# A change to a kernel

A Trainium2 kernel in raw Bass for eight cores. Each change is traced through the code before it is run; then its result is given, and at the end why.

## The inputs

The reference program's inputs, by name, type and shape, before any split over the cores:

~~~text
L0_attn_hidden_states: float32 [4, 2048, 2048]
L0_attn_Wq: float32 [2048, 2048]
L0_attn_bq: float32 [2048]
L0_attn_Wk: float32 [512, 2048]
L0_attn_bk: float32 [512]
L0_attn_Wv: float32 [512, 2048]
L0_attn_bv: float32 [512]
L0_attn_Wo: float32 [2048, 2048]
L0_ffn_down_w: float32 [2048, 1024]
L0_ffn_down_b: float32 [1024]
L0_ffn_up_w: float32 [1024, 2048]
L0_ffn_up_b: float32 [2048]
L0_ffn_router_w: float32 [2048, 8]
L0_ffn_router_b: float32 [8]
L0_ffn_shared_w1: float32 [1024, 1024]
L0_ffn_shared_b1: float32 [1024]
L0_ffn_shared_w2: float32 [1024, 1024]
L0_ffn_shared_b2: float32 [1024]
L0_ffn_core_w: float32 [2048, 2048]
L0_ffn_core_b: float32 [2048]
L0_ffn_e0_w1: float32 [1024, 1024]
L0_ffn_e0_b1: float32 [1024]
L0_ffn_e0_w2: float32 [1024, 1024]
L0_ffn_e0_b2: float32 [1024]
L0_ffn_e1_w1: float32 [1024, 2048]
L0_ffn_e1_b1: float32 [2048]
L0_ffn_e1_w2: float32 [2048, 1024]
L0_ffn_e1_b2: float32 [1024]
L0_ffn_e2_w1: float32 [1024, 3072]
L0_ffn_e2_b1: float32 [3072]
L0_ffn_e2_w2: float32 [3072, 1024]
L0_ffn_e2_b2: float32 [1024]
L0_ffn_e3_w1: float32 [1024, 4096]
L0_ffn_e3_b1: float32 [4096]
L0_ffn_e3_w2: float32 [4096, 1024]
L0_ffn_e3_b2: float32 [1024]
L0_ffn_e4_w1: float32 [1024, 1024]
L0_ffn_e4_b1: float32 [1024]
L0_ffn_e4_w2: float32 [1024, 1024]
L0_ffn_e4_b2: float32 [1024]
L0_ffn_e5_w1: float32 [1024, 2048]
L0_ffn_e5_b1: float32 [2048]
L0_ffn_e5_w2: float32 [2048, 1024]
L0_ffn_e5_b2: float32 [1024]
L0_ffn_e6_w1: float32 [1024, 3072]
L0_ffn_e6_b1: float32 [3072]
L0_ffn_e6_w2: float32 [3072, 1024]
L0_ffn_e6_b2: float32 [1024]
L0_ffn_e7_w1: float32 [1024, 4096]
L0_ffn_e7_b1: float32 [4096]
L0_ffn_e7_w2: float32 [4096, 1024]
L0_ffn_e7_b2: float32 [1024]
~~~

## The kernel

This version passes the check below. Parts that the changes do not touch are left out, as marked.

~~~python
import numpy as np
import ml_dtypes
import concourse.bass as bass
import concourse.mybir as mybir
from concourse.bass_utils import run_bass_kernel_spmd
F32 = mybir.dt.float32
BF16 = mybir.dt.bfloat16
I32 = mybir.dt.int32
AF = mybir.ActivationFunctionType
ALU = mybir.AluOpType
AX = mybir.AxisListType
HID = 2048
T = 1024
L = 1024
NE = 8
HE = [1024, 2048, 3072, 4096, 1024, 2048, 3072, 4096]
NCH = [h // 128 for h in HE]
CH_BASE = np.cumsum([0] + NCH).tolist()
NCH_TOT = sum(NCH)
# ... lines 20 to 26 stand in the diff
EX0 = 17
SW2 = EX0 + 2 * NG
UP0 = SW2 + 1
NBLK = UP0 + 2
# ... lines 31 to 34 left out
class Lane:
# ... lines 36 to 39 left out
    def after(self, *toks):
        for tok in toks:
            if tok is None:
                continue
            c, val = tok
            if self.seen.get(id(c), 0) >= val:
                continue
            self.seen[id(c)] = val
            self.q.append(lambda eng, h=c.h, val=val: eng.wait_ge(h, val))
    def do(self, fn, *toks):
        self.after(*toks)
        self.q.append(fn)
    def step(self, fn, *toks):
        self.after(*toks)
        c = self.count
        c.v += 1
        self.q.append(lambda eng, h=c.h: fn(eng).then_inc(h, 1))
        return (c, c.v)
    def dma(self, c, out, in_, *toks):
        self.after(*toks)
        c.v += 16
        self.q.append(lambda eng, h=c.h: eng.dma_start(out, in_).then_inc(h, 16))
        return (c, c.v)
    def branch(self, count):
# ... lines 64 to 75 stand in the diff
    def run(self, eng):
        for it in self.q:
            it(eng)
def build_nc():
    C = CAP
    nc = bass.Bass("TRN2", target_bir_lowering=False,
                   detect_race_conditions=False)
    def din(name, shape, dt=F32):
        return nc.dram_tensor(name, list(shape), dt, kind="ExternalInput")
    wts = din("wts", (NBLK, 4, 128, 2048))
# ... lines 86 to 88 left out
    bv_b = din("bv_b", (128, 512))
    down_b_t = din("down_b_t", (128, 8))
    up_b_t = din("up_b_t", (128, 16))
    core_b_t = din("core_b_t", (128, 16))
    b1_t = din("b1_t", (128, NCH_TOT + 8))
# ... lines 94 to 105 stand in the diff
        return stx.enter_context(nc.sbuf_tensor(name, list(shape), dt))
    def cnt(name):
        return Count(stx.enter_context(nc.semaphore(name)))
    bank = [stx.enter_context(nc.psum_tensor(f"bk{i}", [128, 512], F32))
            for i in range(8)]
    bankh = [b.bitcast(BF16) for b in bank]
    rA = sb("rA", (128, 16384), F32)
    rB = sb("rB", (128, 8192), F32)
    rC = sb("rC", (128, 8192), F32)
    rD = sb("rD", (128, 4096), F32)
    rE = sb("rE", (128, 4096), F32)
    rS = sb("rS", (128, 4096), F32)
    ms = sb("ms", (128, 6144), F32)
    smx = sb("smx", (128, 528), F32)
    def hv(t):
        return t[:].bitcast(BF16)
    slot = {
# ... lines 123 to 128 left out
    cin = {k: [cnt(f"c{k}_{q}") for q in range(4)] for k in slot}
    bqs = sb("bqs", (128, 16), F32)
    dbs = sb("dbs", (128, 8), F32)
    ubs = sb("ubs", (128, 16), F32)
    cbs = sb("cbs", (128, 16), F32)
# ... lines 134 to 153 stand in the diff
    kvaug = hv(smx)[:, 0:520]
    ksel = hv(smx)[:, 520:776]
    rws = smx[:, 0:512]
    def msl(a, n=512):
        return ms[:, a:a + n]
    cPE, cAC, cDV, cPO = cnt("cPE"), cnt("cAC"), cnt("cDV"), cnt("cPO")
    c_ld = cnt("c_ld")
    c_zf = cnt("c_zf")
# ... lines 162 to 166 left out
    c_ys = [cnt(f"c_ys{i}") for i in range(4)]
    c_ga = [cnt(f"c_ga{i}") for i in range(2)]
    c_rr = cnt("c_rr")
    c_out = cnt("c_out")
    pe, ac, dv, po, sp = Lane(cPE), Lane(cAC), Lane(cDV), Lane(cPO), Lane(None)
    def load(name, blk, *free):
        po.after(*free)
        return [po.dma(cin[name][q], slot[name][:, q * 2048:(q + 1) * 2048],
                       wts.ap()[blk, q]) for q in range(4)]
    bfree = [None] * 8
    def mm(o, lt, r, a, z, skip=False):
        return lambda e: e.matmul(o, lt, r, start=a, stop=z,
                                  skip_group_check=skip)
    def tp(o, i, idn):
        return lambda e: e.transpose(o, i, idn)
    def act(o, i, f, bias=None, scale=None):
        kw = {}
        if bias is not None:
            kw["bias"] = bias
        if scale is not None:
            kw["scale"] = scale
        return lambda e: e.activation(o, i, f, **kw)
    def tt(o, a, b, op):
        return lambda e: e.tensor_tensor(o, a, b, op)
    def ts(o, a, s1, s2, o1, o2=None):
        if o2 is None:
            return lambda e: e.tensor_scalar(o, a, s1, None, o1)
        return lambda e: e.tensor_scalar(o, a, s1, s2, o1, o2)
    def stt(o, a, s, b, o1, o2):
        return lambda e: e.scalar_tensor_tensor(o, a, s, b, o1, o2)
    def cp(o, i):
        return lambda e: e.tensor_copy(o, i)
    def mset(o, val):
        return lambda e: e.memset(o, val)
    wk, xb, wv = [], [[], [], [], []], []
    for q in range(4):
        cs = slice(q * 2048, (q + 1) * 2048)
        wk.append(po.dma(cin["D"][q], slot["D"][:, cs], wts.ap()[0, q]))
# ... lines 205 to 211 left out
    bkb, bvb = msl(0), msl(512)
    for s_, d_ in [(bk_b, bkb), (bv_b, bvb), (bq_t, bqs[:]), (down_b_t, dbs[:]),
                   (up_b_t, ubs[:]), (core_b_t, cbs[:]), (b1_t, b1s[:]),
                   (rb_b, rbb[:]), (cst_f, cf[:]), (cst_h, ch[:])]:
# ... lines 216 to 229 stand in the diff
        "p (s g c) -> p s g c", g=4, c=130)[:, :, :, 128:130]
    t_one = dv.step(mset(ones4d, 1.0))
    t1 = [msl(1024), msl(1536)]
    t2 = [msl(2048), msl(2560)]
# ... lines 234 to 238 left out
    def kv_evict(s, kb, vb, tk, tv):
        i = s % 2
        ring_free = t_kv[s - 8] if s >= 8 else None
        dv.after(t_ld)
        a = dv.step(tt(t1[i], bank[kb][:], bkb, ALU.add), tk)
        bfree[kb] = a
# ... lines 245 to 251 left out
        bfree[vb] = v
# ... lines 253 to 284 left out
    t_x2done = tvs[3]
# ... lines 286 to 289 left out
    for n, b in enumerate((3, 0, 1)):
        pe.after(*xb[b])
        for s4 in range(4):
            s = 4 + 4 * n + s4
            kb = 2 * (s % 3)
            toks = []
# ... lines 296 to 303 left out
            kv_evict(s, kb, kb + 1, toks[0], toks[1])
            while kv_next <= s - 3:
                kv_state(kv_next)
                kv_next += 1
# ... lines 308 to 319 stand in the diff
    wq[3] = load("C1", WQ0 + 3)
    wq[1] = load("A2", WQ0 + 1, t_x2done)
    wq[2] = load("A3", WQ0 + 2, t_x3done)
    OS = ["D", "E", "S", "B0"]
# ... lines 324 to 327 left out
    at = lambda th, h: slot[f"C{th}"][:, h * 512:(h + 1) * 512]
    rdn = [ms[0:48, 5120:5376].bitcast(BF16), ms[0:48, 5376:5632].bitcast(BF16)]
    rcp = ms[0:16, 5632:6144]
    bcs = [msl(0), msl(512)]
# ... lines 332 to 342 left out
        bfree[6] = bfree[7] = c
# ... lines 344 to 349 left out
    def den_mm(th, h):
# ... lines 351 to 353 left out
        f = mm(bank[6 + th][0:16, :], ksel[:, h * 16:h * 16 + 16], sq(th, h),
               h == 0, h == 15)
        return pe.step(f)
    def rden(th, tok):
        a = dv.step(ts(rcp, bank[6 + th][0:16, :], EPS_ATTN, None, ALU.add), tok)
        bfree[6 + th] = a
        b = dv.step(lambda e: e.reciprocal(rcp, rcp), a)
        c = dv.step(cp(rdn[th][0:16, :], rcp), b)
        t_rd[th] = dv.step(tt(rdn[th][32:48, :], rcp, rdn[th][0:16, :],
                              ALU.subtract), c)
    def attn_head(th, h):
        b = pe.step(mm(bank[5][:], sel[:, h * 128:(h + 1) * 128], rdn[th],
                       True, True), t_rd[th], t_sel, bfree[5])
        n = pe.step(mm(bank[4][:], kvaug[:, (h // 4) * 130:(h // 4) * 130 + 128],
# ... lines 368 to 375 stand in the diff
    t1_tok = [None, None]
    q_last = [None] * 4
    nq = 0
    for th in range(2):
        for f_ in range(16):
            bi = nq % 3
            i = nq % 2
            blk = f_ // 4
# ... lines 384 to 429 left out
    y1 = lambda th, oc: rA[:, th * 8192 + oc * 512:th * 8192 + oc * 512 + 512]
    x2b = lambda th, oc: slot[f"B{1 - th}"][:, oc * 512:(oc + 1) * 512]
    gx2 = lambda th, oc: slot[f"C{th}"][:, oc * 512:(oc + 1) * 512]
    xr = [[rA[:, 12288 + i * 512:12288 + (i + 1) * 512] for i in range(4)],
          [msl(1024 + i * 512) for i in range(4)]]
    S1 = [rA[:, 14336:14848], msl(4096)]
    S2 = [rA[:, 14848:15360], msl(4608)]
    sqt = [msl(3072), msl(3584)]
    mean, rstd = msl(0), msl(512)
# ... lines 439 to 441 left out
    t_stat = [None, None]
    t_x2 = [[None] * 16, [None] * 16]
    t_x2b = [[None] * 16, [None] * 16]
    t_gx2 = [[None] * 16, [None] * 16]
# ... lines 446 to 448 left out
    def ln_stats(s1, s2, toks, after_mean):
        a = pe.step(mm(bank[6][:], matf, s1, True, True), bfree[6], *toks)
        b = pe.step(mm(bank[7][:], matf, s2, True, True), bfree[7])
        c = dv.step(cp(mean, bank[6][:]), a, after_mean)
        d = dv.step(tt(rstd, mean, mean, ALU.mult), c)
        e = dv.step(tt(rstd, bank[7][:], rstd, ALU.subtract), b, d)
        bfree[6], bfree[7] = c, e
        f = ac.step(act(rstd, rstd, AF.Sqrt, bias=epsc[:, 0:1]), e)
        return dv.step(lambda en: en.reciprocal(rstd, rstd), f), b
    def ln1_tile(th, oc):
        i = oc % 2
        a = dv.step(tt(tmp[i], y1(th, oc), mean, ALU.subtract), t_stat[th],
                    t_tmp[i])
        b = dv.step(tt(y1(th, oc), tmp[i], rstd, ALU.mult), a)
        t_tmp[i] = b
        t_x2[th][oc] = b
        t_x2b[th][oc] = ac.step(act(x2b(th, oc), y1(th, oc), AF.Copy), b,
                                wo_done[1][3] if th == 1 else t_at[1][15][0])
        t_gx2[th][oc] = ac.step(act(gx2(th, oc), y1(th, oc), AF.Gelu),
                                wo_done[th][3])
    nw = 0
    ys2 = [None, None]
    for th in range(2):
        for oc in range(16):
            bi = nw % 3
            blk = oc // 4
# ... lines 475 to 521 left out
    def router(th):
        pe.after(bfree[5], t_rw)
        for jc in range(16):
            q = jc % 4
            f = mm(bank[5][32 * q:32 * q + 32, :], rws[:, jc * 32:(jc + 1) * 32],
                   y1(th, jc), jc < 4, jc >= 12)
            pe.after(t_x2[th][jc])
            tr = pe.step(f)
        t_lg[th] = dv.step(cp(lgt[th], bank[5][:]), tr)
        bfree[5] = t_lg[th]
    def logits(th):
        if th == 0:
            pe.after(bfree[4])
        for k in range(4):
            ti = 4 * th + k
            t_lgm[ti] = pe.step(mm(bank[4][:, ti * 8:(ti + 1) * 8],
# ... lines 538 to 542 left out
    dn_last = [None, None]
    nd = 0
    def down_tile(th, lc):
        nonlocal nd
        bi = nd % 3
        blk = lc // 4
        pe.after(bfree[bi], dn[blk][lc % 4])
        for jc in range(16):
            pe.after(t_x2b[th][jc])
            f = mm(bank[bi][:],
                   slot["DE"[blk]][:, (lc % 4) * 2048 + jc * 128:
                                   (lc % 4) * 2048 + jc * 128 + 128],
                   x2b(th, jc), jc == 0, jc == 15)
            if jc == 15:
                td = pe.step(f)
            else:
                pe.do(f)
        dn_last[blk] = td
        t_gT[th][lc] = ac.step(act(gT(th, lc), bank[bi][:], AF.Gelu,
                                   bias=dbs[:, lc:lc + 1]), td,
                               wo_done[1][2])
        bfree[bi] = t_gT[th][lc]
        nd += 1
        return td
    grow = lambda ti: hv(ms)[:, ti * 1024:(ti + 1) * 1024]
    t_gr = [None] * 8
    def grow_tile(ti):
        th, k = ti // 4, ti % 4
        bi = 6 + ti % 2
        pe.after(bfree[bi])
        for lc in range(8):
            t = pe.step(tp(bankh[bi][:, lc * 128:(lc + 1) * 128],
                           gT(th, lc)[:, k * 128:(k + 1) * 128], idb),
                        t_gT[th][lc])
        t_gr[ti] = dv.step(cp(grow(ti), bankh[bi][:]), t, t_lgm[7],
# ... lines 578 to 599 stand in the diff
        return ms[:, 5120 + i * 64:5184 + i * 64]
    def bc(a):
# ... lines 602 to 607 stand in the diff
    sm = ms[:, 5728:5736]
    p1 = ms[:, 5736:5744]
    t_e = ms[:, 5744:5752]
    sf = ms[:, 5752:5768]
# ... lines 612 to 616 left out
    def d1(fn, *toks):
        nonlocal t_r
        t_r = dv.step(fn, t_r, *toks)
        return t_r
# ... lines 621 to 623 left out
    def routing():
        nonlocal t_r
        d1(tt(lg, bank[4][:, 0:64], rbb[:], ALU.add), t_lgm[7], t_tmp[0], t_tmp[1])
        bfree[4] = t_r
# ... lines 628 to 645 left out
        for t in range(1, 9):
            d1(tt(cMf[:, t * 8:t * 8 + 8], cMf[:, t * 8 - 8:t * 8],
                  Mf[:, t * 8 - 8:t * 8], ALU.add))
        d1(cp(cM, cMf))
        d1(mset(M9, 0.0))
        tm = d1(cp(M9[:, 0:64], Mf))
        pe.do(mm(bank[3][:, 0:72], oneb, cM, True, False), tm, bfree[3])
        tr = pe.step(mm(bank[3][:, 0:72], trib, M9, False, True))
        d1(red(sm, pr, ALU.add), x)
        d1(lambda e: e.reciprocal(sm, sm))
        d1(tt(p1, t_e, sm, ALU.mult), x2)
        d1(tt(p1, p1, sm, ALU.subtract))
        x3 = ac.step(act(t_e, p1, AF.Exp), t_r)
# ... lines 659 to 664 stand in the diff
        d1(red(sf[:, 8:16], wk_, ALU.add))
        t_sl = d1(cp(slt[:], sf))
        d1(lambda e: e.tensor_reduce(ovm, ov, AX.X, ALU.max))
        d1(ts(ovm, ovm, 0.0, None, ALU.max))
        t_fl = d1(cp(flg[:], ovm))
        d1(ts(sm, t_e, 1.0, None, ALU.add), x3)
        d1(lambda e: e.reciprocal(sm, sm))
        g0 = gat[:, 0:8]
        g1 = gat[:, 8:16]
        d1(ts(g0, sm, 10.0, None, ALU.mult))
        d1(tt(g1, g0, t_e, ALU.mult))
# ... lines 676 to 691 stand in the diff
    nsh = 0
    for hc in range(8):
        for th in range(2):
            bi = nsh % 3
            pe.after(bfree[bi], sw1[hc // 2])
            for lc in range(8):
# ... lines 698 to 702 left out
                if lc == 7:
                    tz = pe.step(f)
                else:
                    pe.do(f)
            t_Us[th][hc] = ac.step(act(Us(th, hc), bank[bi][:], AF.Gelu,
                                       bias=b1s[:, NCH_TOT + hc:NCH_TOT + hc + 1]),
                                   tz, t_d1)
            bfree[bi] = t_Us[th][hc]
            nsh += 1
# ... lines 712 to 717 stand in the diff
            c_sc.v += 16
            def scat(e, ti=ti, k=k):
                return e.indirect_dma_start(
                    xg.ap(), bass.IndirectOffsetOnAxis(
                        ap=slt[:, k * 8 + ti:k * 8 + ti + 1], axis=0),
# ... lines 723 to 867 stand in the diff
                        pe.do(f)
                dst = Yacc[yb][0:m, lh * 512:(lh + 1) * 512]
                if g == 0:
                    t = dv.step(cp(dst, bank[bi][0:m, :]), tm, t_ydma[yb])
                else:
                    t = dv.step(tt(dst, dst, bank[bi][0:m, :], ALU.add), tm,
# ... lines 874 to 910 stand in the diff
    f_y = [cnt(f"f_y{i}") for i in range(4)]
    for ln in (pe, ac, dv, po, sp):
        ln.after(t_fl)
    kept = [ln.branch(c) for ln, c in ((pe, fPE), (ac, fAC), (dv, fDV),
# ... lines 915 to 921 stand in the diff
        lf = list(t_land)
        nzz = 0
        def fload(blk):
            po.after(w_free)
# ... lines 926 to 937 stand in the diff
                    pe.after(fb[bi], tok)
                    for lc in range(8):
                        t = pe.step(tp(bankh[bi][:, lc * 128:lc * 128 + m],
# ... lines 941 to 947 stand in the diff
                    xt.append(fb[bi])
                ya = {}
                for g in range(HE[e] // 1024):
                    gi = GROUPS.index((e, g))
                    ck = fload(EX0 + 2 * gi)
                    us = []
                    for hc in range(8):
                        bi = nzz % 3
                        nzz += 1
                        pe.after(fb[bi], ck[hc // 2], *xt)
# ... lines 958 to 970 stand in the diff
                        us.append(u)
                    xt_free = w_free
                    ck = fload(EX0 + 2 * gi + 1)
                    for lh in range(2):
                        for i, (r, m) in enumerate(tl):
                            bi = 3 + nzz % 3
                            nzz += 1
# ... lines 978 to 984 stand in the diff
                                else:
                                    pe.do(f)
                            dst = Yacc[i][0:m, lh * 512:(lh + 1) * 512]
                            if g == 0:
                                t = dv.step(cp(dst, bank[bi][0:m, :]), w_free, yf[i])
                            else:
                                t = dv.step(tt(dst, dst, bank[bi][0:m, :], ALU.add),
                                            w_free, ya[(i, lh)])
                            fb[bi] = t
# ... lines 994 to 1000 stand in the diff
            ln.after(*yf)
            ln.after(*[t for t in fb if t is not None and t[0] in (fDV, fAC)])
# ... lines 1003 to 1056 stand in the diff
        for k in range(4):
            ti = 4 * th + k
            pe.after(t_acc[ti])
            for lc in range(8):
# ... lines 1061 to 1068 left out
                if k == 3:
# ... lines 1070 to 1072 left out
                    else:
                        bfree[lc] = dv.step(ts(moeT(th, lc), bank[lc][:], 0.1, None,
                                               ALU.mult), t, t_lastmm)
                    t_mo[th][lc] = bfree[lc]
        if th == 0:
# ... lines 1078 to 1115 stand in the diff
                    tu = pe.step(f)
                else:
                    pe.do(f)
            ty = dv.step(stt(y1(th, oc), bank[bi][:], bsum[:, oc:oc + 1],
# ... lines 1120 to 1128 left out
            else:
                s1t = dv.step(tt(S1[th], S1[th], y1(th, oc), ALU.add), ty, s1t)
                s2t = po.step(tt(S2[th], S2[th], sqt[i], ALU.add), tq2, s2t)
                t_sqt[i] = s2t
            nu += 1
# ... lines 1134 to 1146 stand in the diff
        def _(e):
            pe.run(e)
        @blk.scalar
        def _(e):
            ac.run(e)
        @blk.vector
        def _(e):
            dv.run(e)
        @blk.gpsimd
        def _(e):
            po.run(e)
        @blk.sync
        def _(e):
# ... lines 1160 to 1166 left out
def _stage_weights(inp):
# ... lines 1168 to 1188 left out
    col = lambda a: f(a.reshape(-1, 128).T)
# ... lines 1190 to 1195 left out
    m["b1_t"] = f(np.concatenate([col(g(f"e{e}_b1")) for e in range(NE)]
                                 + [col(g("shared_b1"))], axis=1))
    m["b2all"] = f(np.stack([g(f"e{e}_b2") for e in range(NE)] + [g("shared_b2")]))
    rw = np.zeros((128, 16, 32), np.float32)
    rw[:, :, 0:8] = g("router_w").reshape(16, 128, 8).transpose(1, 0, 2)
# ... lines 1201 to 1216 stand in the diff
    h[:, 128:256] = np.triu(np.ones((128, 128)), 1)
    h[:, 256:384] = 1.0
    m["cst_h"] = h.astype(ml_dtypes.bfloat16)
    s = np.zeros((48, 16, 128), np.float32)
# ... lines 1221 to 1246 left out
~~~

## The check

Each version is built for the chip and then run in the instruction-level simulator with its race detector on. The run must end, and the outputs must be finite and agree with the reference within bounds. A version can fail by a data race, a semaphore race, a deadlock, NaN or inf, wrong values, a read of memory that it has not written, or a refusal by the build. The simulator fills memory that was never written with NaN and refuses most reads of bytes that still belong to an earlier tile.

## Change 1, to the kernel above

~~~diff
--- before.py
+++ after.py
@@ -20,7 +20,10 @@
 EPS_ATTN = 1e-6
 EPS_LN = 1e-5
 CAP = [448, 320, 256, 192, 448, 320, 256, 192]
-STRIDE = 1032
+BASE = np.cumsum([0] + CAP).tolist()
+MAIN = BASE[NE]
+OVER = (MAIN + np.cumsum([0] + [1025 - c for c in CAP])).tolist()
+ROWS = OVER[NE]
 GROUPS = [(e, g) for e in range(NE) for g in range(HE[e] // 1024)]
 NG = len(GROUPS)
 WQ0, WO0, DN0, SW1, CO0 = 2, 6, 10, 12, 13
@@ -64,12 +67,12 @@
         kept = (self.q, self.seen, self.count)
         self.q, self.seen, self.count = [], dict(self.seen), count
         return kept
-    def join(self, kept, flag):
+    def join(self, kept, flag, over=True):
         body = self.q
         self.q, self.seen, self.count = kept
         def run_if(eng):
             reg = eng.value_load(flag)
-            with eng.If(reg > 0):
+            with eng.If(reg > 0 if over else reg < 1):
                 for it in body:
                     it(eng)
         self.q.append(run_if)
@@ -94,12 +97,12 @@
     b2all = din("b2all", (9, L))
     rw32 = din("rw32", (128, 512))
     rb_b = din("rb_b", (128, 64))
-    cst_f = din("cst_f", (128, 488))
+    cst_f = din("cst_f", (128, 472))
     cst_h = din("cst_h", (128, 384), BF16)
     sel_h = din("sel_h", (48, 2048), BF16)
     out = nc.dram_tensor("out", [HID, T], F32, kind="ExternalOutput")
-    xg = nc.dram_tensor("xg", [NE * STRIDE, L], BF16, kind="Internal")
-    yd = nc.dram_tensor("yd", [NE * STRIDE, L], F32, kind="Internal")
+    xg = nc.dram_tensor("xg", [ROWS, L], BF16, kind="Internal")
+    yd = nc.dram_tensor("yd", [ROWS, L], F32, kind="Internal")
     import contextlib
     stx = contextlib.ExitStack()
     def sb(name, shape, dt):
@@ -134,20 +137,22 @@
     bsum = sb("bsum", (128, 16), F32)
     b1s = sb("b1s", (128, NCH_TOT + 8), F32)
     rbb = sb("rbb", (128, 64), F32)
-    cf = sb("cf", (128, 488), F32)
+    cf = sb("cf", (128, 472), F32)
     ch = sb("ch", (128, 384), BF16)
     epsc = sb("epsc", (128, 1), F32)
     wc = sb("wc", (128, 256), BF16)
     gat = sb("gat", (128, 16), F32)
     slt = sb("slt", (128, 16), I32)
     flg = sb("flg", (128, 1), I32)
+    zt = sb("zt", (128, 512), BF16)
     matf = cf[:, 0:128]
     selr = cf[:, 128:136]
     w8c = cf[:, 136:200]
     nct = cf[:, 200:264]
     sbase = cf[:, 264:336]
     capc = cf[:, 336:344]
-    wct = cf[:, 344:472]
+    capb = cf[:, 344:408]
+    dlt = cf[:, 408:472]
     idb = ch[:, 0:128]
     trib = ch[:, 128:256]
     oneb = ch[:, 256:384]
@@ -216,14 +221,12 @@
         t_ld = sp.dma(c_ld, d_, s_.ap())
     sel = ms[0:48, 4096:5120].bitcast(BF16)
     t_sel = sp.dma(c_sel, sel, sel_h.ap())
-    zy = rC[:, 0:1024]
-    zt = hv(rC)[:, 0:1024]
     dv.do(mset(epsc[:, 0:1], EPS_LN))
-    t_zm = dv.step(mset(zy, 0.0))
-    for e in range(NE):
-        for r0 in range(0, C[e], 128):
-            t_zf = sp.dma(c_zf, xg.ap()[e * STRIDE + r0:e * STRIDE + r0 + 128, :],
-                          zt, t_zm)
+    wc3 = wc[:].rearrange("p (t k) -> p t k", k=32)
+    t_w0 = dv.step(mset(wc[:], 0.0))
+    t_w0 = dv.step(mset(wc3[:, :, 8:16], 10.0), t_w0)
+    t_w0 = dv.step(mset(wc3[:, :, 16:17], 1.0), t_w0)
+    t_zm = dv.step(mset(zt[:], 0.0))
     skr = [hv(rB)[:, i * 512:(i + 1) * 512] for i in range(8)]
     vr = [hv(rB)[:, 4096 + i * 520:4096 + (i + 1) * 520] for i in range(8)]
     ones4d = hv(rB)[:, 4096:4096 + 8 * 520].rearrange(
@@ -308,12 +311,10 @@
             if s == 7:
                 t_x3done = toks[1]
     t_kvw = toks[1]
-    sp.after(t_x2done)
-    for e in range(NE):
-        for r0 in range(C[e], STRIDE, 128):
-            m = min(128, STRIDE - r0)
-            t_zf = sp.dma(c_zf, yd.ap()[e * STRIDE + r0:e * STRIDE + r0 + m, :],
-                          zy[0:m, :])
+    sp.after(t_kvw, t_zm)
+    for r0 in range(0, MAIN, 128):
+        for a in (0, 512):
+            t_zf = sp.dma(c_zf, xg.ap()[r0:r0 + 128, a:a + 512], zt[:])
     QS = ["S", "A2", "A3", "C1"]
     wq = [None] * 4
     wq[0] = load("S", WQ0)
@@ -368,8 +369,8 @@
                        sq(th, h), True, True), bfree[4])
         c = ac.step(act(bcs[h % 2], bank[5][:], AF.Copy), b, t_bcs[h % 2])
         bfree[5] = c
-        t = dv.step(tt(at(th, h), bank[4][:], bcs[h % 2], ALU.mult), n, c, t_zf,
-                    q_last[3])
+        t = dv.step(tt(at(th, h), bank[4][:], bcs[h % 2], ALU.mult), n, c,
+                    q_last[3] if th else None)
         bfree[4] = t_bcs[h % 2] = t
         return n, t
     t_at = [[None] * 16, [None] * 16]
@@ -578,22 +579,22 @@
                            t_tmp[0], t_tmp[1])
         bfree[bi] = t_gr[ti]
     router(0)
-    for lc in range(2):
-        down_tile(0, lc)
+    down_tile(0, 0)
     t_stat[1], _ = ln_stats(S1[1], S2[1], ys2[1], t_tmp[1])
-    for oc in range(16):
-        ln1_tile(1, oc)
+    down_tile(0, 1)
     logits(0)
-    for lc in range(2, 8):
+    down_tile(0, 2)
+    for lc in range(3, 8):
+        for oc in range(3 * lc - 9, 3 * lc - 6):
+            ln1_tile(1, oc)
         t_d0 = down_tile(0, lc)
+    ln1_tile(1, 15)
     router(1)
     sw1 = load("B1", SW1, t_d0)
     down_tile(1, 4)
     logits(1)
     for lc in (5, 6, 7):
         down_tile(1, lc)
-    co = [None] * 4
-    co[0] = load("E", CO0, dn_last[1])
     def r3(a):
         return a.rearrange("p (t e) -> p t e", e=8)
     def rt(i):
@@ -602,6 +603,7 @@
         return a.unsqueeze(2).to_broadcast((128, 8, 8))
     lg, e1, mk1, lg2, mk2, wk_, pr, Mf = [rt(i) for i in range(8)]
     sl = ms[:, 5632:5704]
+    ge = ms[:, 5936:6000]
     m1 = ms[:, 5704:5712]
     m2 = ms[:, 5712:5720]
     mx = ms[:, 5720:5728]
@@ -659,6 +661,9 @@
         d1(tt(sl, bank[3][:, 0:72], sbase, ALU.add), tr)
         d1(tt(ov, bank[3][:, 64:72], capc, ALU.subtract))
         bfree[3] = t_r
+        d1(tt(ge, sl[:, 0:64], capb, ALU.is_ge))
+        d1(tt(ge, ge, dlt, ALU.mult))
+        d1(tt(sl[:, 0:64], sl[:, 0:64], ge, ALU.add))
         d1(tt(wk_, mk1, sl[:, 0:64], ALU.mult))
         d1(red(sf[:, 0:8], wk_, ALU.add))
         d1(tt(wk_, mk2, sl[:, 0:64], ALU.mult))
@@ -676,16 +681,13 @@
         d1(tt(r3(e1), r3(mk1), bc(g0), ALU.mult))
         d1(tt(r3(wk_), r3(mk2), bc(g1), ALU.mult))
         d1(tt(e1, e1, wk_, ALU.add))
-        wc3 = wc[:].rearrange("p (t k) -> p t k", k=32)
-        d1(cp(wc3[:, :, 8:24], wct.rearrange("p (t k) -> p t k", k=16)))
-        t_wc = d1(ts(wc3[:, :, 0:8], r3(e1), -1.0, 10.0, ALU.mult, ALU.add))
+        t_wc = d1(ts(wc3[:, :, 0:8], r3(e1), -1.0, 10.0, ALU.mult, ALU.add), t_w0)
         return t_sl, t_fl, t_wc
     for ti in range(4):
         grow_tile(ti)
     t_sl, t_fl, t_wc = routing()
     for lc in range(4):
         t_d1 = down_tile(1, lc)
-    co[1] = load("D", CO0 + 1, dn_last[0])
     Us = lambda th, hc: slot["B0"][:, th * 4096 + hc * 512:
                                    th * 4096 + (hc + 1) * 512]
     t_Us = [[None] * 8, [None] * 8]
@@ -712,6 +714,16 @@
         if hc in (1, 3, 5, 7):
             grow_tile(4 + hc // 2)
     t_sh1 = tz
+    f_z = cnt("f_z")
+    po.after(t_fl, t_zf)
+    kept = po.branch(None)
+    t_fz = None
+    for r0 in range(MAIN, ROWS, 128):
+        m = min(128, ROWS - r0)
+        for a in (0, 512):
+            t_fz = po.dma(f_z, xg.ap()[r0:r0 + m, a:a + 512], zt[0:m, :])
+    po.after(t_fz)
+    po.join(kept, flg[0:1, 0:1])
     for ti in range(8):
         for k in range(2):
             po.after(t_gr[ti], t_sl, t_zf)
@@ -723,145 +735,157 @@
                     grow(ti), None).then_inc(c_sc.h, 16)
             po.do(scat)
     t_sc = (c_sc, c_sc.v)
-    CS = ["E", "D", "B1", "E"]
-    co[2] = load("B1", CO0 + 2, t_sh1)
+    HALF = [("E", 0), ("E", 1), ("B1", 0), ("B1", 1), ("S", 0)]
+    CORE_HALF = ("S", 1)
+    stream = []
+    for g in range(NG):
+        stream += [(EX0 + 2 * g + k, h) for k in range(2) for h in range(2)]
+    stream += [(b, h) for b in (SW2, UP0, UP0 + 1) for h in range(2)]
+    hslot = lambda h: slot[h[0]][:, h[1] * 4096:(h[1] + 1) * 4096]
+    have = {}
+    def load_half(key, hs, *free):
+        po.after(*free)
+        toks = [po.dma(cin[hs[0]][2 * hs[1] + q],
+                       hslot(hs)[:, q * 2048:(q + 1) * 2048],
+                       wts.ap()[key[0], 2 * key[1] + q]) for q in range(2)]
+        have[key] = (hslot(hs), toks, hs)
+    npos = 0
+    def stream_into(hs, *free):
+        nonlocal npos
+        if npos < len(stream):
+            load_half(stream[npos], hs, *free)
+            npos += 1
+    def used(key, tok):
+        stream_into(have[key][2], tok)
+    stream_into(HALF[0], dn_last[1])
+    stream_into(HALF[1], dn_last[1])
+    stream_into(HALF[2], t_sh1)
+    stream_into(HALF[3], t_sh1)
+    stream_into(HALF[4], t_sh1, *t_gr)
+    load_half((CO0, 0), CORE_HALF, t_sh1, *t_gr)
     t_yc = [[None] * 16, [None] * 16]
-    co_last = [None] * 4
+    t_co = [None]
     nco = 0
-    for oc in range(16):
-        blk = oc // 4
-        for th in range(2):
-            bi = nco % 3
-            pe.after(bfree[bi], co[blk][oc % 4])
-            for jc in range(16):
-                pe.after(t_gx2[th][jc])
-                f = mm(bank[bi][:],
-                       slot[CS[blk]][:, (oc % 4) * 2048 + jc * 128:
-                                     (oc % 4) * 2048 + jc * 128 + 128],
-                       gx2(th, jc), jc == 0, jc == 15)
-                if jc == 15:
-                    tc = pe.step(f)
-                else:
-                    pe.do(f)
-            t_yc[th][oc] = dv.step(tt(y1(th, oc), y1(th, oc), bank[bi][:],
-                                      ALU.add), tc, t_x2b[th][oc], t_gx2[th][oc])
-            bfree[bi] = t_yc[th][oc]
-            nco += 1
-        if oc % 4 == 3:
-            co_last[blk] = tc
-        if oc == 3:
-            co[3] = load("E", CO0 + 3, co_last[0])
-    RING = ["B1", "E", "C0", "C1"]
-    ring_free = [co_last[2], co_last[3], co_last[3], co_last[3]]
-    order = [(0, 0)]
-    for g in range(1, NG):
-        order += [(g, 0), (g - 1, 1)]
-    order.append((NG - 1, 1))
-    wex = {}
-    npos = 0
-    def next_load(blk):
-        nonlocal npos
-        s = npos % 4
-        npos += 1
-        return s, load(RING[s], blk, ring_free[s])
+    nx = 0
+    def core_tile():
+        nonlocal nco, nx
+        oc, th = nco // 2, nco % 2
+        key = (CO0 + oc // 4, (oc % 4) // 2)
+        w, ck, _hs = have[key]
+        bi = 6 + nx % 2
+        nx += 1
+        pe.after(bfree[bi], ck[oc % 2])
+        for jc in range(16):
+            pe.after(t_gx2[th][jc])
+            f = mm(bank[bi][:], w[:, (oc % 2) * 2048 + jc * 128:
+                                  (oc % 2) * 2048 + jc * 128 + 128],
+                   gx2(th, jc), jc == 0, jc == 15)
+            if jc == 15:
+                tc = pe.step(f)
+            else:
+                pe.do(f)
+        t_yc[th][oc] = dv.step(tt(y1(th, oc), y1(th, oc), bank[bi][:], ALU.add),
+                               tc, t_x2b[th][oc], t_gx2[th][oc])
+        bfree[bi] = t_yc[th][oc]
+        nco += 1
+        t_co[0] = tc
+        if nco % 4 == 0:
+            h = nco // 4
+            if h < 8:
+                load_half((CO0 + h // 2, h % 2), CORE_HALF, tc)
+            else:
+                stream_into(CORE_HALF, tc)
     landing = [hv(ms)[:, 8192 + i * 1024:8192 + (i + 1) * 1024] for i in range(4)]
     Yacc = [msl(i * 1024, 1024) for i in range(4)]
-    XgT = lambda b, lc, n: slot["S"][:, b * 4096 + lc * 512:b * 4096 + lc * 512 + n]
-    Ub = lambda b, hc, a, n: slot["D"][:, b * 4096 + hc * 512 + a:
-                                       b * 4096 + hc * 512 + a + n]
+    XgT = lambda lc, n: slot["D"][:, lc * 512:lc * 512 + n]
+    Ub = lambda hc, a, n: slot["D"][:, 4096 + hc * 512 + a:4096 + hc * 512 + a + n]
     def tiles(e):
         return [(r0, min(128, C[e] - r0)) for r0 in range(0, C[e], 128)]
     nland = 0
     t_land = [t_r, t_r, t_r, t_r]
-    land_of = {}
+    landed = {}
     def xg_load(e):
         nonlocal nland
+        landed[e] = []
         for r0, m in tiles(e):
             i = nland % 4
             nland += 1
             tok = sp.dma(c_lx[i], landing[i][0:m, :],
-                         xg.ap()[e * STRIDE + r0:e * STRIDE + r0 + m, :],
+                         xg.ap()[BASE[e] + r0:BASE[e] + r0 + m, :],
                          t_sc, t_land[i])
-            land_of[(e, r0)] = (i, tok)
-            t_land[i] = None
-            xg_tr_plan.setdefault(e, []).append((r0, m, i, tok))
-    xg_tr_plan = {}
-    xgt_free = [t_sh1, t_sh1]
+            landed[e].append((r0, m, i, tok))
+    xgt_free = dn_last[0]
     t_xgt = {}
-    ntr = 0
-    def xg_transpose(e, last_gr):
-        nonlocal ntr
-        b = e % 2
+    def xg_transpose(e):
+        nonlocal nx
         toks = []
-        for r0, m, i, tok in xg_tr_plan[e]:
-            bi = 6 + ntr % 2
-            ntr += 1
+        for r0, m, i, tok in landed[e]:
+            bi = 6 + nx % 2
+            nx += 1
             pe.after(bfree[bi], tok)
             for lc in range(8):
                 t = pe.step(tp(bankh[bi][:, lc * 128:lc * 128 + m],
                                landing[i][0:m, lc * 128:(lc + 1) * 128],
                                idb[0:m, 0:m]))
             t_land[i] = t
-            dst = slot["S"][:, b * 4096:(b + 1) * 4096].rearrange(
+            dst = slot["D"][:, 0:4096].rearrange(
                 "p (l n) -> p l n", n=512)[:, :, r0:r0 + m]
             src = bankh[bi].rearrange("p (l n) -> p l n", n=128)[:, :, 0:m]
-            c = dv.step(cp(dst, src), t, xgt_free[b], *last_gr)
+            c = dv.step(cp(dst, src), t, xgt_free)
             bfree[bi] = c
             toks.append(c)
         t_xgt[e] = toks
-    u_free = [co_last[1], co_last[1]]
-    t_U = {}
+    u_free = dn_last[0]
+    t_U = [None] * 8
     nz = 0
     nm = 0
     def gemm1(gi):
-        nonlocal nz
+        nonlocal nz, xgt_free
         e, g = GROUPS[gi]
-        s, ck = wex[(gi, 0)]
         for hc in range(8):
+            key = (EX0 + 2 * gi, hc // 4)
+            w, ck, _hs = have[key]
             bi = nz % 3
             nz += 1
-            pe.after(bfree[bi], ck[hc // 2], *t_xgt[e])
+            pe.after(bfree[bi], ck[(hc % 4) // 2], *t_xgt[e])
             for lc in range(8):
-                a = (hc // 2) * 2048 + lc * 256 + (hc % 2) * 128
-                f = mm(bank[bi][:, 0:C[e]], slot[RING[s]][:, a:a + 128],
-                       XgT(e % 2, lc, C[e]), lc == 0, lc == 7)
+                a = ((hc % 4) // 2) * 2048 + lc * 256 + (hc % 2) * 128
+                f = mm(bank[bi][:, 0:C[e]], w[:, a:a + 128], XgT(lc, C[e]),
+                       lc == 0, lc == 7)
                 if lc == 7:
                     tz = pe.step(f)
                 else:
                     pe.do(f)
+            if hc % 4 == 3:
+                used(key, tz)
             col = CH_BASE[e] + g * 8 + hc
-            t_U[(gi, hc)] = ac.step(act(Ub(gi % 2, hc, 0, C[e]),
-                                        bank[bi][:, 0:C[e]], AF.Gelu,
-                                        bias=b1s[:, col:col + 1]),
-                                    tz, u_free[gi % 2])
-            bfree[bi] = t_U[(gi, hc)]
-        ring_free[s] = tz
-        if g == HE[e] // 1024 - 1:
-            xgt_free[e % 2] = tz
+            t_U[hc] = ac.step(act(Ub(hc, 0, C[e]), bank[bi][:, 0:C[e]], AF.Gelu,
+                                  bias=b1s[:, col:col + 1]), tz, u_free)
+            bfree[bi] = t_U[hc]
+        xgt_free = tz
     t_ydma = [t_sc, t_sc, t_sc, t_sc]
     ytile = {}
     ny = 0
     t_y = {}
     def gemm2(gi):
-        nonlocal nm, ny
+        nonlocal nm, ny, u_free
         e, g = GROUPS[gi]
-        last = g == HE[e] // 1024 - 1
-        s, ck = wex[(gi, 1)]
         if g == 0:
             for r0, m in tiles(e):
                 ytile[(e, r0)] = ny % 4
                 ny += 1
         for lh in range(2):
+            key = (EX0 + 2 * gi + 1, lh)
+            w, ck, _hs = have[key]
             for r0, m in tiles(e):
                 bi = 3 + nm % 3
                 nm += 1
                 yb = ytile[(e, r0)]
-                pe.after(bfree[bi], ck[2 * lh], ck[2 * lh + 1])
+                pe.after(bfree[bi], *ck)
                 for hc in range(8):
-                    a = (2 * lh + hc // 4) * 2048 + (hc % 4) * 512
-                    pe.after(t_U[(gi, hc)])
-                    f = mm(bank[bi][0:m, :], Ub(gi % 2, hc, r0, m),
-                           slot[RING[s]][:, a:a + 512], hc == 0, hc == 7)
+                    pe.after(t_U[hc])
+                    f = mm(bank[bi][0:m, :], Ub(hc, r0, m),
+                           w[:, hc * 512:hc * 512 + 512], hc == 0, hc == 7)
                     if hc == 7:
                         tm = pe.step(f)
                     else:
@@ -874,37 +898,36 @@
                                 t_y[(yb, lh)])
                 bfree[bi] = t
                 t_y[(yb, lh)] = t
-        ring_free[s] = tm
-        u_free[gi % 2] = tm
-        return last
+            used(key, tm)
+        u_free = tm
     def y_store(e):
         for r0, m in tiles(e):
             yb = ytile[(e, r0)]
-            t_ydma[yb] = sp.dma(c_ys[yb],
-                                yd.ap()[e * STRIDE + r0:e * STRIDE + r0 + m, :],
+            t_ydma[yb] = sp.dma(c_ys[yb], yd.ap()[BASE[e] + r0:BASE[e] + r0 + m, :],
                                 Yacc[yb][0:m, :], t_y[(yb, 0)], t_y[(yb, 1)])
     xg_load(0)
-    xg_transpose(0, ())
+    xg_transpose(0)
     xg_load(1)
-    for idx, (gi, kind) in enumerate(order):
-        blk = EX0 + 2 * gi + kind
-        wex[(gi, kind)] = next_load(blk)
-        e, g = GROUPS[gi]
-        ng = HE[e] // 1024
-        if kind == 0:
-            gemm1(gi)
-            if g == ng - 1 and e + 1 < NE:
-                xg_transpose(e + 1, ())
-                if e + 2 < NE:
-                    xg_load(e + 2)
-        else:
-            if gemm2(gi):
-                y_store(e)
-    t_lastmm = u_free[(NG - 1) % 2]
-    sw2s, sw2 = next_load(SW2)
-    up0s, up0 = next_load(UP0)
-    up1s, up1 = next_load(UP0 + 1)
+    for gi, (e, g) in enumerate(GROUPS):
+        last = g == HE[e] // 1024 - 1
+        gemm1(gi)
+        if last and e + 1 < NE:
+            xg_transpose(e + 1)
+            if e + 2 < NE:
+                xg_load(e + 2)
+        if HE[e] > 2048:
+            core_tile()
+        gemm2(gi)
+        if last:
+            y_store(e)
+        if HE[e] > 2048:
+            core_tile()
+    t_lastmm = u_free
     t_yall = list(t_ydma)
+    while nco < 32:
+        core_tile()
+    while npos < len(stream):
+        stream_into(HALF[0])
     fPE, fAC, fDV = cnt("fPE"), cnt("fAC"), cnt("fDV")
     f_w = [cnt(f"f_w{q}") for q in range(4)]
     f_x = [cnt(f"f_x{i}") for i in range(4)]
@@ -915,7 +938,7 @@
                                        (po, None), (sp, None))]
     def beyond():
         fb = list(bfree)
-        w_free = t_lastmm
+        w_free = t_co[0]
         xt_free = None
         uf = None
         yf = list(t_yall)
@@ -926,12 +949,12 @@
             return [po.dma(f_w[q], slot["C1"][:, q * 2048:(q + 1) * 2048],
                            wts.ap()[blk, q]) for q in range(4)]
         for e in range(NE):
-            for c0 in range(C[e], STRIDE, 512):
-                n = min(512, STRIDE - c0)
+            for c0 in range(0, 1025 - C[e], 512):
+                n = min(512, 1025 - C[e] - c0)
                 tl = [(r, min(128, n - r)) for r in range(0, n, 128)]
                 xt = []
                 for i, (r, m) in enumerate(tl):
-                    row = e * STRIDE + c0 + r
+                    row = OVER[e] + c0 + r
                     tok = sp.dma(f_x[i], landing[i][0:m, :],
                                  xg.ap()[row:row + m, :], lf[i])
                     bi = 6 + i % 2
@@ -941,7 +964,7 @@
                                        landing[i][0:m, lc * 128:(lc + 1) * 128],
                                        idb[0:m, 0:m]))
                     lf[i] = t
-                    dst = slot["S"][:, 0:4096].rearrange(
+                    dst = slot["D"][:, 0:4096].rearrange(
                         "p (l n) -> p l n", n=512)[:, :, r:r + m]
                     src = bankh[bi].rearrange("p (l n) -> p l n", n=128)[:, :, 0:m]
                     fb[bi] = dv.step(cp(dst, src), t, xt_free, t_lastmm)
@@ -958,13 +981,13 @@
                         for lc in range(8):
                             a = (hc // 2) * 2048 + lc * 256 + (hc % 2) * 128
                             f = mm(bank[bi][:, 0:n], slot["C1"][:, a:a + 128],
-                                   XgT(0, lc, n), lc == 0, lc == 7)
+                                   XgT(lc, n), lc == 0, lc == 7)
                             if lc == 7:
                                 w_free = pe.step(f)
                             else:
                                 pe.do(f)
                         col = CH_BASE[e] + g * 8 + hc
-                        u = ac.step(act(Ub(0, hc, 0, n), bank[bi][:, 0:n], AF.Gelu,
+                        u = ac.step(act(Ub(hc, 0, n), bank[bi][:, 0:n], AF.Gelu,
                                         bias=b1s[:, col:col + 1]), w_free, uf,
                                     t_lastmm)
                         fb[bi] = u
@@ -978,7 +1001,7 @@
                             pe.after(fb[bi], ck[2 * lh], ck[2 * lh + 1], *us)
                             for hc in range(8):
                                 a = (2 * lh + hc // 4) * 2048 + (hc % 4) * 512
-                                f = mm(bank[bi][0:m, :], Ub(0, hc, r, m),
+                                f = mm(bank[bi][0:m, :], Ub(hc, r, m),
                                        slot["C1"][:, a:a + 512], hc == 0, hc == 7)
                                 if hc == 7:
                                     w_free = pe.step(f)
@@ -994,7 +1017,7 @@
                             ya[(i, lh)] = t
                     uf = w_free
                 for i, (r, m) in enumerate(tl):
-                    row = e * STRIDE + c0 + r
+                    row = OVER[e] + c0 + r
                     yf[i] = sp.dma(f_y[i], yd.ap()[row:row + m, :],
                                    Yacc[i][0:m, :], ya[(i, 0)], ya[(i, 1)])
         for ln in (pe, dv, po, ac):
@@ -1003,54 +1026,55 @@
     beyond()
     for ln, k in zip((pe, ac, dv, po, sp), kept):
         ln.join(k, flg[0:1, 0:1])
-    Rr = slot["C1"][:, 0:1024]
-    coef = slot["C1"][0:17, 1024:2048]
-    gb = [[rS[:, i * 2048:i * 2048 + 1024], rS[:, i * 2048 + 1024:i * 2048 + 2048]]
-          for i in range(2)]
-    t_R1 = po.dma(c_rr, Rr[8:17, :], b2all.ap(), t_lastmm)
-    phr = yd.ap().rearrange("(e s) l -> e s l", s=STRIDE)[:, 0, :]
+    Rr = slot["C0"][:, 0:1024]
+    coef = slot["C0"][0:17, 1024:2048]
+    gb = [[msl(i * 2048, 1024), msl(i * 2048 + 1024, 1024)] for i in range(2)]
     po.after(*t_yall)
-    t_R = po.dma(c_rr, Rr[0:8, :], phr)
     pe.after(t_wc, bfree[7])
     for ti in range(8):
         t = pe.step(tp(bankh[7][0:32, ti * 128:(ti + 1) * 128],
                        wc[:, ti * 32:(ti + 1) * 32], idb))
-    t_co = dv.step(cp(coef, bankh[7][0:17, :]), t, t_lastmm)
-    bfree[7] = t_co
+    t_cf = dv.step(cp(coef, bankh[7][0:17, :]), t, t_co[0])
+    bfree[7] = t_cf
     accb = [hv(ms)[:, 8192 + i * 1024:8192 + (i + 1) * 1024] for i in range(4)]
     t_acc = [None] * 8
-    gb_free = [xgt_free[0], xgt_free[0]]
+    gb_free = [[], []]
     accb_free = [t_land[i] for i in range(4)]
+    t_cps = []
     def combine(ti):
         b = ti % 2
-        po.after(gb_free[b], xgt_free[1], *t_yall)
-        for k in range(2):
-            c_ga[b].v += 16
-            def gath(e, k=k):
-                return e.indirect_dma_start(
-                    gb[b][k], None, yd.ap(), bass.IndirectOffsetOnAxis(
-                        ap=slt[:, k * 8 + ti:k * 8 + ti + 1], axis=0)
-                ).then_inc(c_ga[b].h, 16)
-            po.do(gath)
-        tg = (c_ga[b], c_ga[b].v)
+        tg = (c_ga[b], 32 * (ti // 2 + 1))
         a = ac.step(act(gb[b][0], gb[b][0], AF.Copy, scale=gat[:, ti:ti + 1]), tg)
         t_acc[ti] = dv.step(stt(accb[ti % 4], gb[b][1], gat[:, 8 + ti:9 + ti],
                                 gb[b][0], ALU.mult, ALU.add), a, tg,
                             accb_free[ti % 4])
-        gb_free[b] = t_acc[ti]
+    def gathers(src):
+        for ti in range(8):
+            b = ti % 2
+            if ti >= 2:
+                po.after(t_acc[ti - 2])
+            for k in range(2):
+                def gath(e, ti=ti, b=b, k=k):
+                    return e.indirect_dma_start(
+                        gb[b][k], None, src, bass.IndirectOffsetOnAxis(
+                            ap=slt[:, k * 8 + ti:k * 8 + ti + 1], axis=0)
+                    ).then_inc(c_ga[b].h, 16)
+                po.do(gath)
     moeT = lambda th, lc: slot["D"][:, th * 4096 + lc * 512:
                                     th * 4096 + (lc + 1) * 512]
     t_mo = [[None] * 8, [None] * 8]
+    t_R = [(c_rr, 16 * 9)]
     for ti in range(4):
         combine(ti)
     for th in range(2):
         for lc in range(8):
-            pe.after(bfree[lc], sw2[lc // 2])
+            w, ck, _hs = have[(SW2, lc // 4)]
+            pe.after(bfree[lc], ck[(lc % 4) // 2])
             for hc in range(8):
-                a = (lc // 2) * 2048 + hc * 256 + (lc % 2) * 128
-                pe.do(mm(bank[lc][:], slot[RING[sw2s]][:, a:a + 128], Us(th, hc),
+                a = ((lc % 4) // 2) * 2048 + hc * 256 + (lc % 2) * 128
+                pe.do(mm(bank[lc][:], w[:, a:a + 128], Us(th, hc),
                          hc == 0, False), t_Us[th][hc])
-        pe.after(t_R, t_R1, t_co)
+        pe.after(*t_R, t_cf)
         for lc in range(8):
             pe.do(mm(bank[lc][:], Rr[0:17, lc * 128:(lc + 1) * 128],
                      coef[:, th * 512:(th + 1) * 512], False, False))
@@ -1078,38 +1102,51 @@
             for ti in range(4, 8):
                 combine(ti)
     t_sh2 = t
-    S1 = [msl(0), msl(512)]
-    S2 = [msl(1024), msl(1536)]
-    sqt = [msl(2048), msl(2560)]
-    mean, rstd = msl(3072), msl(3584)
+    for over, src in ((True, yd.ap()), (False, yd.ap()[0:MAIN, :])):
+        kept = po.branch(None)
+        gathers(src)
+        po.join(kept, flg[0:1, 0:1], over)
+    po.after(t_co[0])
+    po.dma(c_rr, Rr[8:17, :], b2all.ap())
+    for e in range(NE):
+        po.dma(c_rr, Rr[e:e + 1, :], yd.ap()[BASE[e]:BASE[e] + 1, :])
+    cfl = lambda i: rC[:, i * 512:(i + 1) * 512]
+    S1 = [cfl(2), cfl(3)]
+    S2 = [cfl(4), cfl(5)]
+    sqt = [cfl(6), cfl(7)]
+    mean, rstd = cfl(8), cfl(9)
     tmp4 = [rB[:, i * 512:(i + 1) * 512] for i in range(8)]
     t_bs = dv.step(tt(bsum[:], ubs[:], cbs[:], ALU.add))
     t_sqt = [None, None]
     t_tm = [t_sh2] * 8
     ls = [None, None]
     t_stat = [None, None]
-    def ln2_tile(th, oc):
+    def ln2_sub(th, oc, ln):
         i = (th * 16 + oc) % 8
-        a = po.step(tt(tmp4[i], y1(th, oc), mean, ALU.subtract), t_stat[th], t_tm[i])
-        b = dv.step(tt(y1(th, oc), tmp4[i], rstd, ALU.mult), a)
+        return ln.step(tt(tmp4[i], y1(th, oc), mean, ALU.subtract), t_stat[th],
+                       t_tm[i])
+    def ln2_mul(th, oc, ln, a):
+        i = (th * 16 + oc) % 8
+        b = ln.step(tt(y1(th, oc), tmp4[i], rstd, ALU.mult), a, t_stat[th])
         t_tm[i] = b
         sp.dma(c_out, out.ap()[oc * 128:(oc + 1) * 128, th * 512:(th + 1) * 512],
                y1(th, oc), b)
         return b
-    ups = [(up0s, up0), (up1s, up1)]
     nu = 0
-    dv.after(*t_yall)
-    ac.after(*t_yall)
-    po.after(*t_yall)
+    subs = {}
+    dv.after(t_co[0])
+    ac.after(t_co[0])
+    po.after(t_co[0])
+    t_l2 = []
     for th in range(2):
         for oc in range(16):
             bi = nu % 5
             i = oc % 2
-            s, ck = ups[oc // 8]
-            pe.after(bfree[bi], ck[(oc % 8) // 2])
+            w, ck, _hs = have[(UP0 + oc // 8, (oc % 8) // 4)]
+            pe.after(bfree[bi], ck[(oc % 4) // 2])
             for lc in range(8):
-                a = ((oc % 8) // 2) * 2048 + lc * 256 + (oc % 2) * 128
-                f = mm(bank[bi][:], slot[RING[s]][:, a:a + 128], moeT(th, lc),
+                a = ((oc % 4) // 2) * 2048 + lc * 256 + (oc % 2) * 128
+                f = mm(bank[bi][:], w[:, a:a + 128], moeT(th, lc),
                        lc == 0, lc == 7)
                 pe.after(t_mo[th][lc])
                 if lc == 7:
@@ -1134,13 +1171,27 @@
             if th == 1:
                 if oc == 0:
                     t_stat[0], _ = ln_stats(S1[0], S2[0], ls[0], None)
-                else:
-                    tl_ = ln2_tile(0, oc - 1)
+                k = oc - 3
+                if k >= 0:
+                    t_l2.append(ln2_mul(0, k, dv, subs[k]))
+                k = oc - 1
+                if k >= 0:
+                    subs[k] = ln2_sub(0, k, dv if k % 4 == 3 else po)
         ls[th] = (s1t, s2t)
-    tl_ = ln2_tile(0, 15)
-    t_stat[1], _ = ln_stats(S1[1], S2[1], ls[1], tl_)
+    subs[15] = ln2_sub(0, 15, dv)
+    for k in (13, 14, 15):
+        t_l2.append(ln2_mul(0, k, dv, subs[k]))
+    pe.after(*t_l2[-1:])
+    t_stat[1], _ = ln_stats(S1[1], S2[1], ls[1], t_l2[-1])
     for oc in range(16):
-        ln2_tile(1, oc)
+        if oc % 3 == 2:
+            ln2_mul(1, oc, po, ln2_sub(1, oc, po))
+        else:
+            subs[oc] = ln2_sub(1, oc, dv)
+            if oc % 3 == 1:
+                for k in (oc - 1, oc):
+                    ln2_mul(1, k, dv, subs[k])
+    ln2_mul(1, 15, dv, subs[15])
     sp.after((c_out, c_out.v))
     with nc.Block("all") as blk:
         @blk.tensor
@@ -1201,16 +1252,18 @@
     m["rw32"] = rw.reshape(128, 512)
     m["rb_b"] = f(np.broadcast_to(np.tile(g("router_b"), 8), (128, 64)))
     cost = np.array([2 * 1024 * h for h in HE], np.float32) * np.float32(1e-7)
-    cf = np.zeros((128, 488), np.float32)
+    cf = np.zeros((128, 472), np.float32)
     cf[:, 0:128] = 1.0 / 2048
     for q in range(4):
         for e in range(8):
             cf[32 * q + e, 128 + e] = 1.0
     cf[:, 136:200] = np.tile(8.0 - np.arange(8), 8)
     cf[:, 200:264] = np.tile(-cost, 8)
-    cf[:, 264:336] = np.tile(np.arange(8) * STRIDE + 1.0, 9)
-    cf[:, 336:344] = np.array(CAP) - 1.0
-    cf[:, 344:472] = np.tile(np.r_[np.full(8, 10.0), 1.0, np.zeros(7)], 8)
+    base, cap, over = np.array(BASE[:8]), np.array(CAP), np.array(OVER[:8])
+    cf[:, 264:336] = np.tile(base + 1.0, 9)
+    cf[:, 336:344] = cap - 1.0
+    cf[:, 344:408] = np.tile(base + cap, 8)
+    cf[:, 408:472] = np.tile(over - base - cap, 8)
     m["cst_f"] = cf
     h = np.zeros((128, 384), np.float32)
     h[:, 0:128] = np.eye(128)
~~~

### Trace

1. The hunks, in order.
- Constants: `BASE`, `MAIN`, `OVER`, `ROWS` replace `STRIDE`.
- `join` gets `over`, choosing `reg > 0` or `reg < 1`.
- `cst_f` and `cf` shrink to 472 columns; `xg` and `yd` get `ROWS` rows; `zt` becomes its own tensor.
- `wc` constants are set early by memsets; the zero fill of `yd` goes; `xg` is filled from `zt` on `sp`.
- `attn_head` loses its `t_zf` wait and its `q_last[3]` wait for th 0.
- The `down_tile`/`ln1_tile` order is interleaved.
- `ge`, `capb`, `dlt` move overflow slots to the `OVER` rows.
- A conditional fill on `f_z`.
- Weights stream in half slots (E, B1, S); core tiles use banks 6/7 among the expert GEMMs; XgT and U live in slot D.
- `beyond` uses `OVER`.
- Tail: `Rr`/`coef` in C0, `gb` in `ms`, gathers moved into two branches on `po`, and `t_R` becomes a constant.
- LN2 is split between lanes and its scratch moves to rC.
- Host constants follow.

2. Space. The big regions are 64+32+32+16+16+16+24 = 200 KiB. The small ones in bytes: smx 2112; bqs, dbs, ubs, cbs, bsum 288; b1s 168·4 = 672; rbb 256; cf 1888; ch 768; epsc 4; wc 512; gat and slt 128; flg 4; zt 1024. That is 7656, or about 7712 with the 4-byte tensors padded to 32. The Trainium skill's SBUF page gives about 208 KiB usable, so about 8,000 B remain beyond 200 KiB and roughly 300 are left over. The printed allocations fit.

3. Row arithmetic. `CAP` sums to 2·(448+320+256+192) = 2432 = `MAIN` = 19·128, so `range(0, MAIN, 128)` fills every main row with two 512-column DMAs each. The overflow region of expert e has 1025−C[e] rows. The first overflowing slot equals BASE+CAP, `is_ge` marks it, and adding `dlt` = OVER−BASE−CAP gives exactly OVER[e]. With `sbase` = BASE+1, row BASE[e] itself is the placeholder row that `Rr` reads. A token count of 1024 reaches local slot 1024, which is the last overflow row. The indices close.

4. Does `zt` get read before it is written? `sp.after(t_kvw, t_zm)` precedes the fill, and `t_zm` is the memset's token. The old `t_zf` wait in attention guarded `zy`/`zt` inside rC, which no longer lie there. `t_w0` chains the three `wc` memsets and is waited on at `t_wc`. Closed.

5. The half-slot stream. `stream` has 20·4 + 6 = 86 entries. Five are issued at the start, each of 80 `used` calls issues one, and the last core half's release issues one: 5+80+1 = 86. Core tiles: 14 groups have `HE[e] > 2048`, two tiles each gives 28, and `while nco < 32` does the last four. Each load waits on a token of a matmul traced before it, and each matmul waits on a load traced before it. A wait on a token that an already traced instruction returns cannot close a cycle, since every lane runs in trace order. So this stretch cannot deadlock by itself.

6. That argument fails for tokens written as constants ahead of their increments. There are two: `tg = (c_ga[b], 32 * (ti // 2 + 1))` and `t_R = [(c_rr, 16 * 9)]`. Are the counts right? Each `c_ga[b]` gets two gathers of 16 for each of four ti, so 32, 64, 96, 128 match. `c_rr` gets one `b2all` DMA plus eight placeholder rows, 9·16 = 144. The values match. The position of the increments remains to be checked.

7. The order on `po` after `po.after(*t_yall)`: the branch with `gathers(yd.ap())`, the branch with `gathers(yd.ap()[0:MAIN, :])`, then `po.after(t_co[0])`, then `po.dma(c_rr, Rr[8:17, :], b2all.ap())` and the eight `Rr[e:e + 1, :]` DMAs. Whichever branch is taken runs all eight ti before any `c_rr` DMA is issued. In it, `if ti >= 2: po.after(t_acc[ti - 2])`:
- ti 0, 1: no wait; `c_ga[0]` = `c_ga[1]` = 32.
- ti 2, 3: wait for `t_acc[0]`, `t_acc[1]`.
- ti 4, 5: wait for `t_acc[2]`, `t_acc[3]`.
- ti 6: waits for `t_acc[4]`.

8. Who produces `t_acc[4]`? `combine(4)` is traced at the end of the th 0 pass, under `if th == 0:` with `for ti in range(4, 8): combine(ti)`. Its `dv.step(stt(accb[0], ...))` stands on the Vector queue behind the th 0 evictions, among them `bfree[lc] = dv.step(ts(moeT(th, lc), bank[lc][:], 0.1, None, ALU.mult), t, t_lastmm)`. Some evictions take another path in omitted lines, but the printed `else` puts some on `dv`. Waits on a lane are issued in queue order, so `combine(4)` cannot start before those evictions get their `t`.

9. What does `t` need? In th 0 the Tensor queue has the shared matmuls, then `pe.after(*t_R, t_cf)`, then the `Rr`/`coef` matmuls, then the accumulations that wait for `t_acc[0..3]` and end in `t`. So `t` lies behind the wait for `c_rr >= 144`.

10. Closing the chain: PE waits for `c_rr` 144; `po` issues those DMAs only after the gathers of ti 6 and 7; gather 6 waits for `t_acc[4]`; `t_acc[4]` is on `dv` behind a th 0 eviction; that eviction waits for the PE step behind the `c_rr` wait. Could something break it?
- Could the gather's wait be dropped through `seen`? `t_acc[4]` is a later cDV value than every token `po` took before it (`t_acc[2]`, `t_acc[3]` in the same branch; earlier tokens before), so `wait_ge` is queued.
- Could `c_rr` reach 144 otherwise? Its printed increments are exactly these nine, and the count `po.dma` keeps equals 144 with them.
- Could the branch be skipped? One of `reg > 0` and `reg < 1` is taken for any integer flag, and both bodies hold the same waits.
- Could the DMAs overtake on another queue? They are issued by the same `po` lane, whose sequencer sits in the wait.
The cycle stands whatever the routing. The removed code had `t_R1` and `t_R` issued before any `combine`, so there the waits pointed backwards.

11. Remaining places, briefly. `gb` in `ms` overlays `Yacc`; gathers come after `po.after(*t_yall)`. `coef` and `Rr` in C0 overlay `gx2(0, ·)`; `t_cf` and the `Rr` DMAs wait for `t_co[0]`, the last core matmul. `moeT` in D waits for `t_lastmm`. The `f_z` branch waits for its own DMAs before leaving. No earlier fault appears up to the tail.

12. Weighing: everything before the tail closes on traced tokens, so the run should reach the th 0 pass of the combine. There the PE, Pool and Vector waits form a ring that is independent of timing. The forecast is a deadlock: PE held at `c_rr` 144, `po` at `t_acc[4]`, `dv` at the first th 0 eviction on its queue.

Verdict before the run: it deadlocks (chance of passing: 3 in 100).

### Result

The version failed with a data race.

~~~text
RaceCondition: Single-core race (core 0)
WRITE(rC) without proper synchronization with prior op READ(rC) which is PE instruction #1477, but this WRITE is only synchronized with PE instructions through #1458.
Prior Instruction I-1693 :  PE Matmult out=[dt.float32@bk0_set:[[512, 128], [1, 512]]] in=[dt.bfloat16@rC_set+9216:[[16384, 128], [1, 512]], dt.bfloat16@rD_set+4352:[[8192, 128], [1, 128]]] start_tensor_calc=False stop_tensor_calc=False tile_size=(128, 128) tile_position=(0, 0) 
Current Instruction I-14327 : DVE Reciprocal out=[dt.float32@rC_set+4608:[[8192, 128], [1, 512]]] in=[dt.float32@rC_set+4608:[[8192, 128], [1, 512]]]  update:S[cDV]++1
~~~

## Trying a fix

The write covers `rC` fp32 columns 4608 to 5119, `cfl(9)`: LN2's `rstd`. The read, PE #1477, takes bf16 column 9216 of `rC`, the same bytes: `at(1, 2)` in C1, likely a `Wo` matmul. So the write is LN1's reciprocal. `lambda en: en.reciprocal(rstd, rstd)` looks `rstd` up only when `run` calls it, after `mean, rstd = cfl(8), cfl(9)` has rebound it; the other operands bind while traced. The old rebinding, `msl(3584)`, misdirected it too; the move to `rC` exposed it. The lambda must bind `rstd` at tracing; more waits would leave LN1's own `rstd` uninverted. Separately, the ring of steps 6 to 10 remains: `po` issues the `c_rr` DMAs behind gather 6. They must precede the gathers.

~~~diff
--- before.py
+++ after.py
@@ -456,5 +456,5 @@
         bfree[6], bfree[7] = c, e
         f = ac.step(act(rstd, rstd, AF.Sqrt, bias=epsc[:, 0:1]), e)
-        return dv.step(lambda en: en.reciprocal(rstd, rstd), f), b
+        return dv.step(lambda en, r=rstd: en.reciprocal(r, r), f), b
     def ln1_tile(th, oc):
         i = oc % 2
@@ -1103,12 +1103,12 @@
                 combine(ti)
     t_sh2 = t
+    po.after(t_co[0])
+    po.dma(c_rr, Rr[8:17, :], b2all.ap())
+    for e in range(NE):
+        po.dma(c_rr, Rr[e:e + 1, :], yd.ap()[BASE[e]:BASE[e] + 1, :])
     for over, src in ((True, yd.ap()), (False, yd.ap()[0:MAIN, :])):
         kept = po.branch(None)
         gathers(src)
         po.join(kept, flg[0:1, 0:1], over)
-    po.after(t_co[0])
-    po.dma(c_rr, Rr[8:17, :], b2all.ap())
-    for e in range(NE):
-        po.dma(c_rr, Rr[e:e + 1, :], yd.ap()[BASE[e]:BASE[e] + 1, :])
     cfl = lambda i: rC[:, i * 512:(i + 1) * 512]
     S1 = [cfl(2), cfl(3)]
~~~

Each reciprocal now inverts the columns its own Sqrt wrote, behind `f`, so LN1 no longer touches `rC`. The nine `c_rr` DMAs still follow `t_yall` and `t_co[0]`, still total 144, and now wait for no `t_acc`, which opens the ring. No storage is added. The race stopped the run early, so everything from LN1 to the tail is untested: left-out lines, such as the routing tiles beside `ge`, may hide another fault. A pass is likelier than not. Chance of passing: 69 in 100.

The patched version passed the check.

The run confirms both edits together; neither was tested alone, so the deadlock stays an inference from code, and the patched version was not run on a chip. It cures the race: LN1 inverts its own `rstd`. The sentence above that LN1 no longer touches `rC` goes too far: `ln1_tile` still writes `gx2` into C0 and C1, and only the reciprocal has left `rC`. Moving the `c_rr` DMAs makes the gathers wait for no further matmul: the last half load, `stream_into(CORE_HALF, tc)`, already made `po` wait for the token in `t_co[0]`, so `seen` drops the second wait. That the reader is a `Wo` matmul remains a guess at left-out lines.

## Why change 1 failed

The deciding rule is Python's: a lambda looks up an enclosing variable when it is called, and `Lane.run` calls it after `build_nc` has made its last assignment to `rstd`. Before the change the same lambda hit `msl(3584)`, LN1's `sqt[1]`, away from C1; why its values passed is not shown.

The second rule concerns the ring: a wait on a constant count needs its increments queued, on their own lane, ahead of anything there that depends on that wait.

A chip can be harmed by the race: attention data may be overwritten before it is read. Apart from the race, and in any order, LN1 multiplies by an unreciprocated deviation, as the code already did before the change. The Trainium skill's architecture page calls unsynchronised concurrent access a real hazard.

The trace in hindsight. Step 1 noted that LN2's "scratch moves to rC", but no step asked which queued lambda reads `rstd` late. Step 11's "No earlier fault appears up to the tail" is false. It took every operand as fixed when traced, while the bare lambda in `ln_stats` and the second assignment to `rstd` are both printed.

The deadlock of steps 7 to 10 still follows from the code, but the failing version never showed it, because the race stopped the run first. The patched version lacks that ring: its `c_rr` DMAs precede the gathers. Step 12's "the run should reach the th 0 pass of the combine" is false, since the race in LN1 comes before it. The sums in steps 2, 3 and 5 recount correctly.

To carry over. When a builder queues lambdas and a change adds or alters a later assignment to a name, check every earlier lambda that reads the name at emission, and trace it with the final value.
